# A change to a kernel

A Trainium2 kernel in raw Bass. Each change is traced through the code before it is run; then its result is given, and at the end why.

## The inputs

The reference program's inputs, by name, type and shape:

~~~text
x: float32 [4, 1024, 1024]
fside_BxSxS_0: float32 [4, 1024, 1024]
cond_512: float32 [4, 256]
L0_cond_w: float32 [1024]
L0_cond_u: float32 [1024]
L0_ffn_workspace: float32 [16, 1024]
L0_ffn_compete_w: float32 [16, 1024]
L0_ffn_compete_b: float32 [16]
L0_ffn_write_w: float32 [1024, 1024]
L0_ffn_write_b: float32 [1024]
L0_ffn_in_proj_w: float32 [3072, 1024]
L0_ffn_in_proj_b: float32 [3072]
L0_ffn_out_proj_w: float32 [1024, 1024]
L0_ffn_out_proj_b: float32 [1024]
L0_ffn_ig_w: float32 [1, 1024]
L0_ffn_ig_b: float32 [1]
L0_ffn_norm_pre_w: float32 [1024]
L0_ffn_norm_post_w: float32 [1024]
~~~

## The kernel

This version passes the check below. Parts that the changes do not touch are left out, as marked.

~~~python
import concourse.bass as bass
from concourse import mybir
from contextlib import ExitStack
fp32 = mybir.dt.float32
bf16 = mybir.dt.bfloat16
ALU = mybir.AluOpType
ACT = mybir.ActivationFunctionType
AXX = mybir.AxisListType.X
P = 128
B, T, C = 4, 1024, 1024
TD = 256
S, K = 16, 4
H = C // 64
NC = C // P
NT = B * NC
BS = B * S
HS = H * S
HP = H // 2
Q = 4
TQ = T // Q
EXP_CAP = 10686474581524.463
ER_CAP = 2.0 ** 62
BIG = 3.0e38
SCALE = 0.125
def wait(eng, sem, count):
    if not (isinstance(count, int) and count <= 0):
        eng.wait_ge(sem, count)
def exists(n):
    return not isinstance(n, int) or 0 <= n < NT
def over_tiles(eng, body, lag):
    fill = 4
    for n in range(fill):
        body(n, n % 2)
    with eng.Fori(fill // 2, NT // 2 - 1) as j:
        for p in range(2):
            body(j * 2 + p, p)
    for n in range(NT - 2, NT + lag):
        body(n, n % 2)
def build(nc, xT, kT, x, cond, w_cols, u_cols, work_t, cw_cols, npre_cols, cb_col, wr_T, wr_b, wq, wk_T,
          wv_T, bq_cols, bk_cols, bv_cols, wo_T, wo_b, npost, out):
    with ExitStack() as ctx:
        def sb(name, shape, dt=fp32):
            return ctx.enter_context(nc.sbuf_tensor(name, shape, dt))
        def sem(name):
            return ctx.enter_context(nc.semaphore(name))
        x0T_d = nc.dram_tensor("x0T_scratch", [NT, P, T], fp32).ap()
        x1T_d = nc.dram_tensor("x1T_scratch", [NT, P, C], fp32).ap()
        A_d = nc.dram_tensor("A_scratch", [B, HP, P, NC * 32], fp32).ap()
        Bm_d = nc.dram_tensor("B_scratch", [B, 2, P, C], fp32).ap()
        sb_d = nc.dram_tensor("score_bias_scratch", [B, HP, 32], fp32).ap()
        xres = sb("xres", [P, NT, NC, P])
        ident = sb("ident", [P, P])
        cwz = sb("cwz", [P, NC, 32])
        cws = sb("cws", [P, 2, 32])
        sumsq_w = sb("sumsq_w", [P, 32])
        fold = sb("fold", [P, S])
        rows = sb("rows", [P, P])
        ones_row, head0_row = rows[0:1, :], [rows[64:65, :], rows[96:97, :]]
        tiny = sb("tiny", [P, 4])
        decay = sb("decay", [P, B, NC])
        gain = sb("gain", [P, B, NC])
        ucol = sb("ucol", [P, NT])
        wcol = sb("wcol", [P, NT])
        small = sb("small", [P, 32])
        cbcol = sb("cbcol", [BS, 1])
        bqc = sb("bqc", [P, HP])
        bkc = sb("bkc", [P, HP])
        bvc = sb("bvc", [P, HP])
        nprec = sb("nprec", [P, NC])
        top8 = sb("top8", [BS, 24])
        hstat = sb("hstat", [P, 4])
        work = sb("work", [P, 18944])
        def cut(at, n):
            return work[:, at:at + n]
        banks = [ctx.enter_context(nc.psum_tensor(f"bank{i}", [P, 2 * 512], fp32)) for i in range(4)]
# ... lines 76 to 83 left out
        def csem(name):
            cond_sems.append(cond_ctx.enter_context(nc.semaphore(name)))
            return cond_sems[-1]
# ... lines 87 to 90 left out
        def constants_sp(sp):
            sp.dma_start(kbuf[0], kT[0, :, :]).then_inc(k_in[0], 16)
            sp.dma_start(condb.rearrange("p (b d) -> p b d", b=B),
                         cond.rearrange("(o b) d -> o b d", o=1).broadcast_to([P, B, TD])).then_inc(cin, 16)
            for dst, src in ((wcol[:], w_cols), (ucol[:], u_cols), (cwraw, cw_cols), (nprec[:], npre_cols),
                             (cbcol[:], cb_col), (bqc[:], bq_cols), (bkc[:], bk_cols), (bvc[:], bv_cols)):
# ... lines 97 to 110 left out
        def constants_dve(dve):
            n = [0]
            def step(ins):
                n[0] += 1
                ins.then_inc(c_dve, 1)
                dve.wait_ge(c_dve, n[0])
# ... lines 117 to 125 left out
            dve.wait_ge(cin, 9 * 16)
            step(nc.vector.tensor_reduce(small[:, 0:4], condb.rearrange("p (b d) -> p b d", b=B), AXX, ALU.add))
            step(nc.vector.tensor_tensor(cwz[:, :, 0:S], cwraw.rearrange("p (c s) -> p c s", c=NC),
                                         nprec[:].rearrange("p (c o) -> p c o", o=1).broadcast_to([P, NC, S]),
                                         ALU.mult))
            dve.wait_ge(c_act, 3)
            step(nc.vector.tensor_scalar(small[:, 8:12], small[:, 4:8], 1.0, None, ALU.add))
            step(nc.vector.reciprocal(small[:, 12:16], small[:, 8:12]))
            step(nc.vector.tensor_scalar(small[:, 16:20], small[:, 12:16], 0.5, 0.5, ALU.mult, ALU.add))
            step(nc.vector.tensor_scalar(small[:, 20:24], small[:, 12:16], 0.2, 0.8, ALU.mult, ALU.add))
            half = small[:, 16:20].rearrange("p (b o) -> p b o", o=1).broadcast_to([P, B, NC])
            g4 = small[:, 20:24].rearrange("p (b o) -> p b o", o=1).broadcast_to([P, B, NC])
            step(nc.vector.tensor_tensor(decay[:], wcol[:].rearrange("p (b c) -> p b c", b=B), half, ALU.mult))
            step(nc.vector.tensor_copy(gain[:], g4))
            step(nc.vector.memset(head0_row[1], 0.0))
            step(nc.vector.memset(head0_row[1].rearrange("o (b r) -> o b r", b=B)[:, :, 0:S], 1.0))
        def constants_act(act):
            act.wait_ge(cin, 9 * 16)
            nc.scalar.activation(wcol[:], wcol[:], ACT.Exp).then_inc(c_act, 1)
            act.wait_ge(c_act, 1)
            nc.scalar.activation(wcol[:], wcol[:], ACT.Exp, scale=-1.0).then_inc(c_act, 1)
            act.wait_ge(c_dve, 10)
            nc.scalar.activation(small[:, 4:8], small[:, 0:4], ACT.Exp, scale=-1.0).then_inc(c_act, 1)
# ... lines 149 to 159 left out
        lgacc = cut(17408, B * TQ).rearrange("p (b t) -> p b t", b=B)
        ps_num = banks[0:2]
        ps_nat = banks[2]
        ps_lg = banks[3]
        x0_out = csem("x0_out")
        ek_raw, eu_raw, er_raw = csem("ek_raw"), csem("eu_raw"), csem("er_raw")
# ... lines 166 to 172 left out
        with nc.Block() as block:
            @block.sync
            def _(sp):
                def body(n, p):
                    if exists(n + 1) and not (isinstance(n, int) and n == 0):
                        wait(sp, dv_used, n)
                        sp.dma_start(kbuf[1 - p], kT[n + 1, :, :]).then_inc(k_in[1 - p], 16)
                    if exists(n) and not (isinstance(n, int) and n == 0):
                        wait(sp, s_ok, n - 1)
                        sp.dma_start(rbuf[p], xT[n, :, :]).then_inc(r_in[p], 16)
                    if exists(n - 2):
                        wait(sp, x0_ok, n - 1)
                        sp.dma_start(x0T_d[n - 2, :, :], x0T).then_inc(x0_out, 16)
                constants_sp(sp)
                over_tiles(sp, body, 2)
                sp.wait_ge(x0_out, 16 * NT)
            @block.scalar
            def _(act):
                def exp_k(n, p):
                    wait(act, k_in[p], (n // 2 + 1) * 16)
                    wait(act, ek_ok, n)
                    nc.scalar.activation(ekr, kbuf[p], ACT.Exp).then_inc(ek_raw, 1)
                def exp_uk(n, p):
                    wait(act, delta_ok, n)
                    nc.scalar.activation(eur, kbuf[p], ACT.Exp, bias=ucol[:, bass.ds(n, 1)]).then_inc(eu_raw, 1)
                nc.scalar.preload_act_table_set("natural_log_exp_and_others")
                exp_k(0, 0)
                constants_act(act)
                exp_uk(0, 0)
                act.wait_ge(c_dve, 19)
                def body(n, p):
                    if exists(n - 1):
                        wait(act, er_ok, n)
                        nc.scalar.activation(rbuf[1 - p], rbuf[1 - p], ACT.Ln, bias=1.0).then_inc(l1_ok, 1)
                        wait(act, den_ok, n)
                        d = den[1 - p]
                        nc.scalar.activation(d, d, ACT.Relu, bias=tiny[:, 0:1]).then_inc(guard_ok, 1)
                        wait(act, guard_ok, n)
                        nc.scalar.activation(d, d, ACT.Ln, bias=tiny[:, 1:2]).then_inc(l2_ok, 1)
                    if exists(n):
                        wait(act, r_in[p], (n // 2 + 1) * 16)
                        nc.scalar.activation(rbuf[p], rbuf[p], ACT.Exp, scale=-1.0).then_inc(er_raw, 1)
                    if exists(n - 2):
                        wait(act, x0_ok, n - 1)
                        wait(act, lg_ok, n - 2)
                        nc.scalar.activation(sq, x0T, ACT.Square).then_inc(sq_ok, 1)
                        nc.scalar.activation(cws[:, p, :], cwz[:, (n - 2) % NC, :], ACT.Copy).then_inc(cws_ok, 1)
                    if exists(n + 1):
                        exp_k(n + 1, 1 - p)
                        exp_uk(n + 1, 1 - p)
                    if exists(n - 1):
                        wait(act, s_ok, n)
                        nc.scalar.activation(den[1 - p], den[1 - p], ACT.Exp, scale=-1.0).then_inc(y_ok, 1)
                    if exists(n - 2):
                        wait(act, lg_ok, n - 1)
                        nc.scalar.activation(lgacc[:, (n - 2) // NC, :], ps_lg[:, 0:TQ], ACT.Copy).then_inc(lg_add, 1)
                        wait(act, nat_ok, n - 1)
                        nc.scalar.activation(xres[:, n - 2, :, :].rearrange("p a c -> p (a c)"), ps_nat[:, :],
                                             ACT.Copy).then_inc(nat_ev, 1)
                over_tiles(act, body, 2)
            @block.vector
            def _(dve):
                constants_dve(dve)
                nc.vector.memset(lgacc, 0.0).then_inc(lg_zero, 1)
                def body(n, p):
                    if exists(n):
                        wait(dve, ek_raw, n + 1)
                        wait(dve, df_ok, n)
                        nc.vector.tensor_scalar(ek, ekr, EXP_CAP, None, ALU.min).then_inc(ek_ok, 1)
                    if exists(n - 1):
                        wait(dve, er_raw, n)
                        nc.vector.tensor_scalar(rbuf[1 - p], rbuf[1 - p], ER_CAP, None, ALU.min).then_inc(er_ok, 1)
                    if exists(n):
                        wait(dve, ek_ok, n + 1)
                        wait(dve, nb_ok, n)
                        nc.vector.tensor_tensor(ekv, ek, kbuf[p], ALU.mult).then_inc(ekv_ok, 1)
                        wait(dve, eu_raw, n + 1)
                        wait(dve, den_ok, n - 1)
                        nc.vector.scalar_tensor_tensor(delta[p], eur, EXP_CAP, ek, ALU.min, ALU.subtract)\
                            .then_inc(delta_ok, 1)
                    if exists(n - 2):
                        wait(dve, y_ok, n - 1)
                        wait(dve, num_ok, n - 1)
                        wait(dve, x0_out, (n - 2) * 16)
                        wait(dve, lg_ok, n - 2)
                        wait(dve, nat_ok, n - 2)
                        g = gain[:].rearrange("p b c -> p (b c)")[:, bass.ds(n - 2, 1)]
                        nc.vector.scalar_tensor_tensor(x0T, ps_num[p][:, :], g, den[p], ALU.mult, ALU.mult)\
                            .then_inc(x0_ok, 1)
                    if exists(n):
                        dec = decay[:].rearrange("p b c -> p (b c)")[:, bass.ds(n, 1)].broadcast_to([P, T])
                        wait(dve, sum1_ok, n)
                        nc.vector.tensor_tensor_scan(db[:, ::-1], dec, ek[:, ::-1], 0.0, ALU.mult, ALU.add)\
                            .then_inc(db_ok, 1)
                        wait(dve, x0_ok, n - 1)
                        nc.vector.tensor_tensor_scan(den[p], dec, ek, 0.0, ALU.mult, ALU.add).then_inc(df_ok, 1)
                        wait(dve, ekv_ok, n + 1)
                        wait(dve, num_ok, n)
                        nc.vector.tensor_tensor_scan(nf, dec, ekv, 0.0, ALU.mult, ALU.add).then_inc(nf_ok, 1)
                        nc.vector.tensor_tensor_scan(nb[:, ::-1], dec, ekv[:, ::-1], 0.0, ALU.mult, ALU.add)\
                            .then_inc(nb_ok, 1)
                over_tiles(dve, body, 3)
            @block.gpsimd
            def _(pool):
                constants_pool(pool)
                def body(n, p):
                    if exists(n):
                        wait(pool, delta_ok, n + 1)
                        nc.gpsimd.tensor_tensor(kbuf[p], delta[p], kbuf[p], ALU.mult).then_inc(dv_ok, 1)
                    if exists(n - 1):
                        wait(pool, l1_ok, n)
                        wait(pool, l2_ok, n)
                        nc.gpsimd.tensor_tensor(den[1 - p], den[1 - p], rbuf[1 - p], ALU.add).then_inc(s_ok, 1)
                    if exists(n):
                        wait(pool, df_ok, n + 1)
                        wait(pool, db_ok, n + 1)
                        nc.gpsimd.tensor_tensor(den[p], den[p], db, ALU.add).then_inc(sum1_ok, 1)
                        wait(pool, sum1_ok, n + 1)
                        nc.gpsimd.tensor_tensor(den[p], den[p], delta[p], ALU.add).then_inc(den_ok, 1)
                over_tiles(pool, body, 1)
            @block.tensor
            def _(pe):
                pe.wait_ge(c_id, 8)
                def body(n, p):
                    def numerator(v, have, used, k):
                        wait(pe, have, n + 1)
                        for h in range(2):
                            cols = slice(512 * h, 512 * h + 512)
                            last = nc.tensor.matmul(ps_num[p][:, cols], ident[:], v[:, cols], start=(k == 0),
                                                    stop=(k == 2), skip_group_check=True)
                        if used:
                            last.then_inc(used, 1)
                    if exists(n - 2):
                        wait(pe, x0_ok, n - 1)
                        wait(pe, nat_ev, n - 2)
                        for tc in range(NC):
                            last = nc.tensor.transpose(ps_nat[:, tc * P:(tc + 1) * P], x0T[:, tc * P:(tc + 1) * P],
                                                       ident[:])
                        last.then_inc(nat_ok, 1)
                    if exists(n):
                        numerator(kbuf[p], dv_ok, dv_used, 0)
                    if exists(n - 2):
                        wait(pe, sq_ok, n - 1)
                        wait(pe, cws_ok, n - 1)
                        if isinstance(n, int) and n == 2:
                            pe.wait_ge(lg_zero, 1)
                        wait(pe, lg_add, n - 2)
                        nc.tensor.matmul(ps_lg[:, 0:TQ], ident[:], lgacc[:, (n - 2) // NC, :], start=True,
                                         stop=False, skip_group_check=True)
                        for k, (w, v) in enumerate(((cws[:, p, :], x0T), (sumsq_w[:], sq))):
                            for q in range(Q):
                                last = nc.tensor.matmul(ps_lg[32 * q:32 * q + 32, 0:TQ], w,
                                                        v[:, q * TQ:(q + 1) * TQ], start=False, stop=(k == 1),
                                                        skip_group_check=True)
                        last.then_inc(lg_ok, 1)
                    if exists(n):
                        numerator(nf, nf_ok, None, 1)
                        numerator(nb, nb_ok, num_ok, 2)
                over_tiles(pe, body, 2)
        CH = C // 2
# ... lines 333 to 344 left out
        Bmat = [cut(at, 2048).rearrange("p (i x) -> p i x", i=2) for at in (14336, 0)]
        sbias = sb("sbias", [P, 2, HS])
        bias_in = [sem("score_bias_in_0"), sem("score_bias_in_1")]
        lognat = cut(16384, NC * BS).rearrange("p (t x) -> p t x", t=NC)
# ... lines 349 to 353 left out
        def stage_sem(held, name):
            if name not in held:
                held[name] = sem(name)
            return held[name]
        def load_bias(sp, t, b):
            wait(sp, bias_in[t], 16 * b)
            sp.dma_start(sbias[:, b % 2, :], sb_d[b:b + 1, :, :].rearrange("o h r -> o (h r)").broadcast_to([P, HS]))\
                .then_inc(bias_in[t], 16)
        xTb = [cut(at, 1024).rearrange("p (c t) -> p c t", c=NC) for at in (3072, 2048)]
        xT_in = [[sem(f"xT_in_{t}_even"), sem(f"xT_in_{t}_odd")] for t in range(2)]
        def load_x(sp, t, b, tc, m, p):
            if t == 0:
                src = x0T_d[b * NC:(b + 1) * NC, :, bass.ds(tc * P, P)].rearrange("c p t -> p c t")
            else:
                src = x1T_d[m, :, :].rearrange("p (c t) -> p c t", c=NC)
            sp.dma_start(xTb[p], src).then_inc(xT_in[t][p], 16)
        b_out = [[sem(f"B_out_{t}_{i}") for i in range(4)] for t in range(2)]
        def slot_of(i):
            k = i - HP
            return (k % 2, k // 2) if k < 6 else (k % 4, 0)
        def head(t):
            def hsem(name):
                return stage_sem(head_sems, f"head_{name}")
# ... lines 377 to 389 left out
            ss_ps, kn_ok, vn_ok, kt_ps, vt_ps = (hsem(x) for x in ("ssq_ps", "kk_nat", "vv_nat", "kkT_ps", "vvT_ps"))
            prod_ps, ev_a, ev_d, sb_ps, sb_ok = (hsem(x) for x in ("prod_ps", "ev_act", "ev_dve", "sb_ps", "sb"))
            psA, psB, psX, ps3 = banks[0], banks[1], banks[3], banks[2]
            psC, psK = ps3[:, 0:512], ps3[:, 512:1024]
            psW, psT = psB[:, 0:512], psB[:, 512:1024]
            def prod(i):
                return banks[(0, 3)[i % 2] if i < HP else (0, 3, 1, 2)[i % 4]]
            def wait_product(eng, i, copies=3):
                if i >= 0:
                    eng.wait_ge(ev_d if i % 2 else ev_a,
                                2 * (i // 2 + 1) if i < HP else HP + 3 * ((i - HP) // 2) + copies)
            def keep_warm(ps, n):
                for _ in range(n):
                    nc.tensor.matmul(ps[:, 0:512], ident[:], xres[:, 0, 0:4, :], start=True, stop=True)
            with nc.Block() as block:
                @block.sync
                def _(sp):
                    def piece(slot, w, i):
                        sp.dma_start(ring[slot], w[:, 4 * i:4 * i + 4, :]).then_inc(w_in[slot], 16)
                    piece(0, wr_T, 0)
                    piece(1, wr_T, 1)
                    if t == 0:
                        sp.wait_ge(lgt_ps, 1)
                        for h in range(2):
                            half = slice(CH * h, CH * h + CH)
                            sp.dma_start(obrow[h], wo_b[half].rearrange("(o c) -> o c", o=1)).then_inc(c_in, 16)
                            sp.dma_start(ws[64 * h:64 * h + 64, :], work_t[:, half]).then_inc(c_in, 16)
                        sp.dma_start(npb, npost.rearrange("(o c) -> o c", o=1).broadcast_to([P, C])).then_inc(c_in, 16)
                    for h in range(2):
                        sp.dma_start(wbb[64 * h:64 * h + 64, :], wr_b[CH * h:CH * h + CH]
                                     .rearrange("(o c) -> o c", o=1).broadcast_to([BS, CH])).then_inc(c_in, 16)
                    for slot, w, i, free, count in ((2, wk_T, 0, wt_ps, 1), (0, wk_T, 1, wr_ps, 1),
                                                    (1, wv_T, 0, wr_ps, 2), (2, wv_T, 1, kk_ps, 1),
                                                    (0, wq, 0, kk_ps, 2), (1, wq, 1, vv_ps, 1)):
                        sp.wait_ge(free, count)
                        piece(slot, w, i)
                    sp.wait_ge(sb_ok, 2)
                    for h in range(2):
                        sp.dma_start(sb_d[:, 4 * h:4 * h + 4, :].rearrange("(o b) h s -> o h b s", o=1),
                                     sbrow[h].rearrange("o (h b s) -> o h b s", h=4, b=B)).then_inc(st_s, 16)
                    for i in range(HP):
                        wait_product(sp, i)
                        sp.dma_start(A_d[2:B, i, :, :].rearrange("b p x -> p b x"),
                                     stageA[i % 4].rearrange("p (b x) -> p b x", b=2)).then_inc(st_a[i % 4], 16)
                        if i % 2:
                            sp.dma_start(ring[i // 4][:, i % 4 - 1:i % 4 + 1, :], wo_T[:, i - 1:i + 1, :])\
                                .then_inc(wo_in[i // 2], 16)
                    sp.wait_ge(st_s, 32)
                    load_bias(sp, t, 0)
                    for i in range(HP, 2 * HP):
                        k, r32 = (i - HP) // 4, (i - HP) % 4 * 32
                        wait_product(sp, i, 3 if slot_of(i)[1] else 1)
                        for b in range(2, B):
                            slot = slot_of(i)[0]
                            sp.dma_start(Bm_d[b, k, r32:r32 + 32, :], stageB[slot][32 * b - 64:32 * b - 32, :])\
                                .then_inc(b_out[t][slot], 16)
                        if i == HP + 3:
                            load_bias(sp, t, 1)
                            load_x(sp, t, 0, 0, 0, 0)
                    for i in range(4):
                        sp.wait_ge(st_a[i], 16 * 2)
                @block.tensor
                def _(pe):
# ... lines 453 to 490 left out
                    def unfold(ps, src, done):
                        for j in range(4):
                            last = nc.tensor.transpose(ps[:, j * P:(j + 1) * P], src[:, j * P:(j + 1) * P], ident[:])
                        last.then_inc(done, 1)
# ... lines 495 to 526 left out
                    for i in range(2 * HP):
                        hp, slot = i % HP, i % HP // 4
                        ps = prod(i)
                        if i < HP + 2:
                            wait_product(pe, i - 2)
                        elif i >= HP + 4:
                            wait_product(pe, i - 4)
                        if i < HP:
                            if i % 4 == 0:
                                pe.wait_ge(w_in[slot], 16 * 3)
                            for c in range(NC):
                                last = nc.tensor.matmul(ps[:, c * P:(c + 1) * P],
                                                        ring[slot][:, hp % 4, c * P:(c + 1) * P], kkz[:, hp, :, :],
                                                        start=True, stop=True)
                        else:
                            pe.wait_ge(vv_ok, 4)
                            if i % 2 == 0:
                                pe.wait_ge(wo_in[hp // 2], 16)
                            for h in range(2):
                                cols = slice(512 * h, 512 * h + 512)
                                last = nc.tensor.matmul(ps[:, cols], vvz[:, hp, :, :], ring[slot][:, hp % 4, cols],
                                                        start=True, stop=(hp > 0))
                                if hp == 0:
                                    last = nc.tensor.matmul(ps[:, cols], head0_row[h], obrow[h],
                                                            start=False, stop=True)
                        last.then_inc(prod_ps, 1)
                    wait_product(pe, 2 * HP - 4)
                    keep_warm(prod(2 * HP - 4), 3)
                def copy_product(eng, copy, i):
                    eng.wait_ge(prod_ps, i + 1)
                    done, ps = ev_d if i % 2 else ev_a, prod(i)
                    if i < HP:
                        new = ps[:, :].rearrange("p (c b r) -> p b c r", c=NC, b=B)
                        copy(Amat[:, :, i, :].rearrange("p b (c r) -> p b c r", c=NC), new[:, 0:2, :, :])\
                            .then_inc(done, 1)
                        wait(eng, st_a[i % 4], 16 * (i // 4))
                        copy(stageA[i % 4].rearrange("p (b c r) -> p b c r", b=2, c=NC), new[:, 2:B, :, :])\
                            .then_inc(done, 1)
                    else:
                        k, r32 = (i - HP) // 4, (i - HP) % 4 * 32
                        slot, held = slot_of(i)
                        if not held:
                            copy(stageB[slot], ps[64:P, :]).then_inc(done, 1)
                        for b in range(2):
                            if i < HP + 2:
                                for j in (2 * b, 2 * b + 1):
                                    eng.wait_ge(st_a[j], 16 * 2)
                            copy(Bmat[k][r32:r32 + 32, b, :], ps[32 * b:32 * b + 32, :]).then_inc(done, 1)
                        if held:
                            eng.wait_ge(b_out[t][slot], 32 * held)
                            copy(stageB[slot], ps[64:P, :]).then_inc(done, 1)
                @block.gpsimd
                def _(pool):
                    for s in cond_sems if t == 0 else tail_sems.values():
                        pool.sem_clear(s)
                @block.scalar
                def _(act):
                    nc.scalar.preload_act_table_set("natural_log_exp_and_others")
                    if t == 0:
                        act.wait_ge(lgt_ps, 1)
                        ss = psA[:, :].rearrange("p (g q r) -> p g q r", g=2 * B, q=Q)[:, :, :, S]
                        sm = small[:].rearrange("p (g q) -> p g q", g=2 * B)
                        nc.scalar.activation(sm, ss, ACT.Ln, bias=tiny[:, 2:3], scale=1.0 / C).then_inc(nat_ln, 1)
                        act.wait_ge(nat_ln, 1)
                        nc.scalar.activation(small[:], small[:], ACT.Exp, scale=-0.5).then_inc(nat_rstd, 1)
                    act.wait_ge(lgT_ps, 1)
                    nc.scalar.activation(lgT[0:BS, 0:T], psB[0:BS, :], ACT.Identity, bias=cbcol[:]).then_inc(lgT_ok, 1)
                    act.wait_ge(sel_ok, 2)
                    nc.scalar.activation(top8[:, 16:20], top8[:, 0:4], ACT.Exp, bias=top8[:, 20:21],
                                         accum_out=top8[:, 21:22]).then_inc(e4_ok, 1)
                    nc.scalar.activation(ew[0:BS, :], lgT[0:BS, 0:T], ACT.Exp, bias=top8[:, 20:21]).then_inc(e_ok, 1)
                    act.wait_ge(xb_ps, 1)
                    nc.scalar.activation(Xb[:, 0:512], psX[:, 0:512], ACT.Copy).then_inc(xb_a, 1)
                    act.wait_ge(t2_ok, 1)
                    nc.scalar.activation(nat[0], tsum, ACT.Square, accum_out=hstat[:, 0:1]).then_inc(ssq_ok, 1)
                    act.wait_ge(ss_ps, 1)
                    nc.scalar.activation(hstat[:, 1:2], psT[:, 0:1], ACT.Ln, bias=tiny[:, 2:3], scale=1.0 / C)\
                        .then_inc(ln_ok, 1)
                    act.wait_ge(ln_ok, 1)
                    nc.scalar.activation(hstat[:, 2:3], hstat[:, 1:2], ACT.Exp, scale=-0.5).then_inc(rs_ok, 1)
                    act.wait_ge(kk_ps, 2)
                    nc.scalar.activation(nat[0], psK, ACT.Copy).then_inc(kn_ok, 1)
                    act.wait_ge(vv_ps, 2)
                    nc.scalar.activation(nat[1], psC, ACT.Copy).then_inc(vn_ok, 1)
                    for i in range(0, 16, 2):
                        copy_product(act, lambda o, x: nc.scalar.activation(o, x, ACT.Copy), i)
                @block.vector
                def _(dve):
                    nc.vector.memset(WTz, 0.0).then_inc(wtz0, 1)
                    nc.vector.memset(lgT[0:BS, T:T + 4], BIG).then_inc(wtz0, 1)
                    if t == 0:
                        dve.wait_ge(nat_rstd, 1)
                        for b in range(B):
                            src = psA[:, b * 256:(b + 1) * 256].rearrange("p (h q r) -> p h q r", h=2, q=Q)
                            rst = small[:, b * 8:(b + 1) * 8].rearrange("p (h q o) -> p h q o", h=2, o=1)
                            dst = lognat[:, :, b * S:(b + 1) * S].rearrange("p (q h) s -> p h q s", h=2)
                            nc.vector.tensor_tensor(dst, src[:, :, :, 0:S], rst.broadcast_to([P, 2, Q, S]),
                                                    ALU.mult).then_inc(lognat_ok, 1)
                    dve.wait_ge(lgT_ok, 1)
                    nc.vector.max(top8[:, 0:8], lgT[0:BS, 0:T]).then_inc(dtop, 1)
                    dve.wait_ge(dtop, 1)
                    nc.vector.tensor_copy(top8[:, 8:12], top8[:, 0:4]).then_inc(sel_ok, 1)
                    nc.vector.tensor_scalar(top8[:, 20:21], top8[:, 0:1], -1.0, None, ALU.mult).then_inc(sel_ok, 1)
                    dve.wait_ge(sel_ok, 1)
                    dve.wait_ge(wtz0, 2)
                    nc.vector.match_replace(repl[0:BS, 0:T + 4], top8[:, 8:16], lgT[0:BS, 0:T + 4], -BIG)\
                        .then_inc(repl_ok, 1)
                    dve.wait_ge(repl_ok, 1)
                    nc.vector.tensor_tensor(repl[0:BS, 0:T], repl[0:BS, 0:T], lgT[0:BS, 0:T], ALU.not_equal)\
                        .then_inc(mask_ok, 1)
                    dve.wait_ge(e4_ok, 1)
                    nc.vector.reciprocal(top8[:, 22:23], top8[:, 21:22]).then_inc(mask_ok, 1)
                    dve.wait_ge(mask_ok, 2)
                    dve.wait_ge(e_ok, 1)
                    nc.vector.scalar_tensor_tensor(ew[0:BS, :], repl[0:BS, 0:T], top8[:, 22:23], ew[0:BS, :],
                                                   ALU.mult, ALU.mult).then_inc(w_ok, 1)
                    dve.wait_ge(wt_ps, 1)
                    nc.vector.tensor_copy(WTz[:, :, :, 0:S], psC.rearrange("p (t b s) -> p t b s", t=NC, b=B))\
                        .then_inc(wtz_ok, 1)
                    dve.wait_ge(c_in, 16 * (7 if t == 0 else 2))
                    nc.vector.tensor_tensor(wbb, wbb, ws, ALU.add).then_inc(t1_ok, 1)
                    dve.wait_ge(xb_ps, 1)
                    nc.vector.tensor_copy(Xb[:, 512:1024], psX[:, 512:1024]).then_inc(xb_d, 1)
                    dve.wait_ge(xbt_ps, 1)
                    nc.vector.tensor_copy(XbT.rearrange("p c (b s) -> p c b s", b=B),
                                          psA[:, :].rearrange("p (c b r) -> p c b r", c=NC, b=B)[:, :, :, 0:S])\
                        .then_inc(xbt_ok, 1)
                    nc.vector.memset(cut(8192, 2048), 0.0).then_inc(kz, 1)
                    dve.wait_ge(wr_ps, 2)
                    dve.wait_ge(t1_ok, 1)
                    nc.vector.tensor_tensor(tsum, psW, wbb, ALU.add).then_inc(t2_ok, 1)
                    dve.wait_ge(rs_ok, 1)
                    for h in range(2):
                        rows = slice(64 * h, 64 * h + 64)
                        nc.vector.scalar_tensor_tensor(ws[rows, :], tsum[rows, :], hstat[rows, 2:3],
                                                       npb[rows, CH * h:CH * h + CH], ALU.mult, ALU.mult)\
                            .then_inc(ws_ok, 1)
                    dve.wait_ge(wst_ps, 1)
                    nc.vector.tensor_copy(wsT.rearrange("p (h j) x -> p j h x", h=2),
                                          psC.rearrange("p (j h x) -> p j h x", j=4, h=2)).then_inc(wsT_ok, 1)
                    dve.wait_ge(kz, 1)
                    for ps, z, bias, have, done in ((psT, kkz, bkc, kt_ps, kk_ok), (psW, vvz, bvc, vt_ps, vv_ok)):
                        dve.wait_ge(have, 1)
                        for h in range(2):
                            for e in range(2):
                                rows = slice(64 * e, 64 * e + 64)
                                nc.vector.tensor_tensor(
                                    z[rows, 4 * h:4 * h + 4, :, S * e:S * e + S],
                                    ps[rows, :].rearrange("p (j g b s) -> p j g b s", j=4, g=2, b=B)[:, :, h, :, :],
                                    bias[rows, 4 * h:4 * h + 4].rearrange("p (h o i) -> p h o i", o=1, i=1)
                                    .broadcast_to([64, 4, B, S]), ALU.add).then_inc(done, 1)
                        if z is kkz:
                            dve.wait_ge(sb_ps, 1)
                            for h in range(2):
                                nc.vector.tensor_copy(sbrow[h], psK[32 * h:32 * h + 1, :]).then_inc(sb_ok, 1)
                    for i in range(1, 16, 2):
                        copy_product(dve, nc.vector.tensor_copy, i)
        x1s = [cut(4096 + 1024 * i, 1024) for i in (0, 1)]
        y = cut(6144, C)
        sc = [cut(7168 + 256 * i, 256) for i in (0, 1)]
        att, attT = cut(7680, 256), cut(7936, 256)
        x1T, lp = cut(8192, C), cut(9216, P)
        xo = [cut(8192, C), cut(9216, C)]
        junks = [cut(9344, 512).bitcast(bf16), cut(16384, 512).bitcast(bf16)]
        stat = sb("stat", [P, 8])
        mx, den16 = sb("mx", [P, H]), sb("den16", [P, H])
        def tail(t):
            first = t == 0
            junk = junks[t]
            def tsem(name):
                return stage_sem(tail_sems, f"tail_{name}")
            x1_out, xo_in = (
                [tsem(f"{v}_even"), tsem(f"{v}_odd")] for v in ("x1_out", "xo_in"))
            sc_ps, mx_ok, sub_ok, e_ok, sum_ok, rc_ok, att_ok = (
                tsem(v) for v in ("scores_ps", "max", "sub", "exp", "sum", "rcp", "att"))
            bias_ok, mat_in = tsem("bias"), tsem("matrices_in")
            at_ps, at_ev, o_ps, y_ok, ssq_ok, ln_ok, rs_ok, x1_ok = (
                tsem(v) for v in ("attT_ps", "attT", "out_ps", "y", "ssq", "ln", "rstd", "x1"))
            saved = tsem("x1_saved")
            if first:
                x1T_out, xt_ps, xt_ev, ssq2_ok, ln2_ok, rs2_ok, l_ps, lp_ok, l2_ps, l_ok = (
                    tsem(v) for v in ("x1T_out", "x1T_ps", "x1T", "ssq2", "ln2", "rstd2", "l_ps", "lp",
                                      "l2_ps", "logits"))
            else:
                fin = tsem("final")
            def wait_Bm(eng):
                for k in range(4):
                    eng.wait_ge(b_out[t][k], 32 * (3, 3, 1, 1)[k])
            ps_s = [banks[0][:, 0:256], banks[0][:, 512:768]]
            ps_at, ps_l = banks[1][:, 0:256], banks[1][:, 512:640]
            ps_l2 = banks[1][:, 640:656]
            ps_o, ps_x = banks[2], banks[3]
            with nc.Block() as block:
                @block.sync
                def _(sp):
                    def store(m, p):
                        if first:
                            wait(sp, xt_ev, m + 1)
                            sp.dma_start(x1T_d[m, :, :], x1T).then_inc(x1T_out, 16)
                        else:
                            wait(sp, fin, m + 1)
                            sp.dma_start(out[m, :, :], x1s[p]).then_inc(x1_out[p], 16)
                    def load_residual(m, p):
                        if not first:
                            wait(sp, fin, m - 1)
                            sp.dma_start(xo[p], x[m, :, :]).then_inc(xo_in[p], 16)
                    def step(b, tc, m, p):
                        if not (isinstance(m, int) and m == 0):
                            wait(sp, sc_ps, m - 1)
                            load_x(sp, t, b, tc, m, p)
                        if exists(m - 4):
                            store(m - 4, p)
                        if exists(m - 2):
                            load_residual(m - 2, p)
                    wait_Bm(sp)
                    for b in range(B):
                        if b == 0:
                            for tc in range(4):
                                step(0, tc, tc, tc % 2)
                        else:
                            with sp.Fori(0, 2) as j:
                                for p in range(2):
                                    step(b, j * 2 + p, j * 2 + (b * NC + p), p)
                        for tc in range(4, NC):
                            if 2 <= b + 1 < B:
                                i, part = (b + 1) % 2, tc % 2
                                if tc == 4:
                                    wait(sp, o_ps, NC * b)
                                    wait(sp, mat_in, 64 * (b - 1))
                                if tc < 6:
                                    sp.dma_start(Amat[:, i, 4 * part:4 * part + 4, :],
                                                 A_d[b + 1, 4 * part:4 * part + 4, :, :].rearrange("h p x -> p h x"))\
                                        .then_inc(mat_in, 16)
                                else:
                                    sp.dma_start(Bmat[part][:, i, :], Bm_d[b + 1, part, :, :]).then_inc(mat_in, 16)
                            step(b, tc, b * NC + tc, tc % 2)
                        if 2 <= b + 1 < B:
                            sp.wait_ge(mat_in, 64 * b)
                            load_bias(sp, t, b + 1)
                    for m in range(NT - 4, NT):
                        store(m, m % 2)
                        if m + 2 < NT:
                            load_residual(m + 2, m % 2)
                    if first:
                        sp.wait_ge(x1T_out, 16 * NT)
                    else:
                        for p in range(2):
                            sp.wait_ge(x1_out[p], 16 * NT // 2)
                @block.tensor
                def _(pe):
                    def scores(m, p, part):
                        i = m // NC % 2
                        if part == 0:
                            wait(pe, bias_in[t], (m // NC + 1) * 16)
                            wait(pe, xT_in[t][p], (m // 2 + 1) * 16)
                            wait(pe, bias_ok, m - 1)
                        for c in range(4 * part, 4 * part + 4):
                            last = nc.tensor.matmul(ps_s[p], xTb[p][:, c, :], Amat[:, i, :, c * 32:c * 32 + 32],
                                                    start=(c == 0), stop=(c == NC - 1))
                        if part == 1:
                            last.then_inc(sc_ps, 1)
                    def body(m, p):
                        if exists(m + 1):
                            scores(m + 1, 1 - p, 0)
                        if exists(m):
                            wait(pe, att_ok, m + 1)
                            wait(pe, at_ev, m)
                            for k in range(2):
                                last = nc.tensor.transpose(ps_at[:, k * P:(k + 1) * P], att[:, k * P:(k + 1) * P],
                                                           ident[:])
                            last.then_inc(at_ps, 1)
                        if exists(m + 1):
                            scores(m + 1, 1 - p, 1)
                        if exists(m):
                            i = m // NC % 2
                            wait(pe, at_ev, m + 1)
                            wait(pe, y_ok, m)
                            for k in range(2):
                                for h in range(2):
                                    cols = slice(512 * h, 512 * h + 512)
                                    last = nc.tensor.matmul(ps_o[:, cols], attT[:, k * P:(k + 1) * P],
                                                            Bmat[k][:, i, cols], start=(k == 0), stop=(k == 1),
                                                            skip_group_check=True)
                            last.then_inc(o_ps, 1)
                        if first and exists(m - 2):
                            wait(pe, xt_ev, m - 1)
                            wait(pe, l_ok, m - 2)
                            for c in range(NC):
                                q = c % Q
                                last = nc.tensor.matmul(ps_l[32 * q:32 * q + 32, :], cwz[:, c, :],
                                                        x1T[:, c * P:(c + 1) * P], start=(c < Q), stop=(c >= Q),
                                                        skip_group_check=True)
                            last.then_inc(l_ps, 1)
                        if first and exists(m - 1):
                            wait(pe, x1_ok, m)
                            for c in range(NC):
                                last = nc.tensor.transpose(ps_x[:, c * P:(c + 1) * P],
                                                           x1s[1 - p][:, c * P:(c + 1) * P], ident[:])
                            last.then_inc(xt_ps, 1)
                        if first and exists(m - 2):
                            wait(pe, lp_ok, m - 1)
                            nc.tensor.matmul(ps_l2, lp, fold[:], start=True, stop=True).then_inc(l2_ps, 1)
                    scores(0, 0, 0)
                    scores(0, 0, 1)
                    over_tiles(pe, body, 2 if first else 0)
                @block.vector
                def _(dve):
                    def submax(m, p):
                        s3 = sc[p].rearrange("p (h s) -> p h s", h=H)
                        wait(dve, sc_ps, m + 1)
                        wait(dve, bias_in[t], (m // NC + 1) * 16)
                        nc.vector.tensor_tensor(sc[p], ps_s[p], sbias[:, m // NC % 2, :], ALU.add)\
                            .then_inc(bias_ok, 1)
                        wait(dve, bias_ok, m + 1)
                        nc.vector.tensor_reduce(mx[:], s3, AXX, ALU.max).then_inc(mx_ok, 1)
                        wait(dve, mx_ok, m + 1)
                        nc.vector.tensor_tensor(s3, s3,
                                                mx[:].rearrange("p (h o) -> p h o", o=1).broadcast_to([P, H, S]),
                                                ALU.subtract).then_inc(sub_ok, 1)
                    def body(m, p):
                        if exists(m):
                            e3 = sc[p].rearrange("p (h s) -> p h s", h=H)
                            wait(dve, e_ok, m + 1)
                            nc.vector.tensor_reduce(den16[:], e3, AXX, ALU.add).then_inc(sum_ok, 1)
                            wait(dve, sum_ok, m + 1)
                            nc.vector.reciprocal(den16[:], den16[:]).then_inc(rc_ok, 1)
                            wait(dve, rc_ok, m + 1)
                            wait(dve, at_ps, m)
                            nc.vector.tensor_tensor(att.rearrange("p (h s) -> p h s", h=H), e3,
                                                    den16[:].rearrange("p (h o) -> p h o", o=1)
                                                    .broadcast_to([P, H, S]), ALU.mult).then_inc(att_ok, 1)
                        if first and exists(m - 3):
                            n = m - 3
                            wait(dve, l2_ps, m - 2)
                            wait(dve, rs2_ok, m - 2)
                            nc.vector.tensor_scalar(lognat[:, n % NC, bass.ds(n // NC * S, S)], ps_l2,
                                                    stat2[1 - p][:, 2:3],
                                                    None, ALU.mult).then_inc(l_ok, 1)
                        if exists(m - 1):
                            n = m - 1
                            wait(dve, o_ps, m)
                            wait(dve, x1_ok, m - 1)
                            nc.vector.tensor_tensor(y.rearrange("p (c x) -> p c x", c=NC),
                                                    ps_o[:, :].rearrange("p (c x) -> p c x", c=NC),
                                                    xres[:, bass.ds(n // NC * NC, NC), n % NC, :],
                                                    ALU.add).then_inc(y_ok, 1)
                        if exists(m + 1):
                            submax(m + 1, 1 - p)
                        if exists(m - 1):
                            wait(dve, rs_ok, m)
                            if not first:
                                wait(dve, x1_out[1 - p], (m - 1) // 2 * 16)
                            else:
                                wait(dve, saved, m - 2)
                                wait(dve, xt_ps, m - 2)
                                wait(dve, ssq2_ok, m - 2)
                            nc.vector.scalar_tensor_tensor(x1s[1 - p], y, stat[:, 2:3], npb, ALU.mult, ALU.mult)\
                                .then_inc(x1_ok, 1)
                    submax(0, 0)
                    over_tiles(dve, body, 3 if first else 1)
                @block.scalar
                def _(act):
                    nc.scalar.preload_act_table_set("natural_log_exp_and_others")
                    def expo(m, p):
                        wait(act, sub_ok, m + 1)
                        nc.scalar.activation(sc[p], sc[p], ACT.Exp, scale=SCALE).then_inc(e_ok, 1)
                    def body(m, p):
                        if exists(m):
                            wait(act, at_ps, m + 1)
                            wait(act, o_ps, m)
                            nc.scalar.activation(attT, ps_at, ACT.Copy).then_inc(at_ev, 1)
                        if exists(m - 1):
                            wait(act, y_ok, m)
                            nc.scalar.activation(junk, y, ACT.Square, accum_out=stat[:, 0:1]).then_inc(ssq_ok, 1)
                            wait(act, ssq_ok, m)
                            nc.scalar.activation(stat[:, 1:2], stat[:, 0:1], ACT.Ln, bias=tiny[:, 2:3],
                                                 scale=1.0 / C).then_inc(ln_ok, 1)
                            wait(act, ln_ok, m)
                            nc.scalar.activation(stat[:, 2:3], stat[:, 1:2], ACT.Exp, scale=-0.5).then_inc(rs_ok, 1)
                        if exists(m + 1):
                            expo(m + 1, 1 - p)
                        if first and exists(m - 2):
                            wait(act, l_ps, m - 1)
                            nc.scalar.activation(lp, ps_l, ACT.Copy).then_inc(lp_ok, 1)
                        if first and exists(m - 1):
                            q = stat2[1 - p]
                            wait(act, x1_ok, m)
                            wait(act, l_ok, m - 2)
                            nc.scalar.activation(junk, x1s[1 - p], ACT.Square, accum_out=q[:, 0:1])\
                                .then_inc(ssq2_ok, 1)
                            wait(act, ssq2_ok, m)
                            nc.scalar.activation(q[:, 1:2], q[:, 0:1], ACT.Ln, bias=tiny[:, 2:3],
                                                 scale=1.0 / C).then_inc(ln2_ok, 1)
                            wait(act, ln2_ok, m)
                            nc.scalar.activation(q[:, 2:3], q[:, 1:2], ACT.Exp, scale=-0.5).then_inc(rs2_ok, 1)
                            wait(act, xt_ps, m)
                            wait(act, l_ps, m - 1)
                            wait(act, x1T_out, (m - 1) * 16)
                            nc.scalar.activation(x1T, ps_x[:, :], ACT.Copy).then_inc(xt_ev, 1)
                    expo(0, 0)
                    if first:
                        wait_Bm(act)
                    over_tiles(act, body, 2 if first else 1)
                if first:
                    @block.gpsimd
                    def _(pool):
                        for s in head_sems.values():
                            pool.sem_clear(s)
                        def body(m, p):
                            wait(pool, x1_ok, m + 1)
                            nc.gpsimd.tensor_copy(xres[:, bass.ds(m // NC * NC, NC), m % NC, :],
                                                  x1s[p].rearrange("p (c x) -> p c x", c=NC)).then_inc(saved, 1)
                        over_tiles(pool, body, 0)
                else:
                    @block.gpsimd
                    def _(pool):
                        def body(m, p):
                            wait(pool, x1_ok, m + 1)
                            wait(pool, xo_in[p], (m // 2 + 1) * 16)
                            nc.gpsimd.tensor_tensor(x1s[p], x1s[p], xo[p], ALU.add).then_inc(fin, 1)
                        over_tiles(pool, body, 0)
        stat2 = [sb("stat_even", [P, 4]), sb("stat_odd", [P, 4])]
        for t in range(2):
            head(t)
            if t == 0:
                cond_ctx.close()
            tail(t)
def kernel(**inputs):
    import numpy as np
    import concourse.bacc as bacc
    from concourse.bass_utils import run_bass_kernel_spmd
    i = {k: np.asarray(v) for k, v in inputs.items()}
    def cols(v, rep=1):
        return np.tile(v.reshape(-1, P).T, (1, rep))
    def chunked(w):
        return w.reshape(-1, P, w.shape[1]).transpose(1, 0, 2)
    ipw, ipb = i["L0_ffn_in_proj_w"], i["L0_ffn_in_proj_b"]
    arrays = {
        "xT": i["x"].transpose(0, 2, 1).reshape(NT, P, T),
        "kT": i["fside_BxSxS_0"].transpose(0, 2, 1).reshape(NT, P, T),
        "x_nat": i["x"].reshape(NT, P, C),
        "cond": i["cond_512"],
        "w_cols": cols(i["L0_cond_w"], B),
        "u_cols": cols(i["L0_cond_u"], B),
        "workspace": np.tile(i["L0_ffn_workspace"], (B, 1)),
        "cw_cols": chunked(i["L0_ffn_compete_w"].T).reshape(P, NC * S),
        "npre_cols": cols(i["L0_ffn_norm_pre_w"]),
        "cb_col": np.tile(i["L0_ffn_compete_b"], B).reshape(BS, 1),
        "wr_T": chunked(i["L0_ffn_write_w"].T),
        "wr_b": i["L0_ffn_write_b"],
        "wq": chunked(ipw[:C]),
        "wk_T": chunked(ipw[C:2 * C].T),
        "wv_T": chunked(ipw[2 * C:].T),
        "bq_cols": cols(ipb[:C]),
        "bk_cols": cols(ipb[C:2 * C]),
        "bv_cols": cols(ipb[2 * C:]),
        "wo_T": chunked(i["L0_ffn_out_proj_w"].T),
        "wo_b": i["L0_ffn_out_proj_b"],
        "npost": i["L0_ffn_norm_post_w"],
    }
    nc = bacc.Bacc("TRN2", target_bir_lowering=False, num_devices=1)
    fed, args = {}, []
    for name, a in arrays.items():
        a = np.ascontiguousarray(a)
        fed[f"in_{name}"] = a
        args.append(nc.dram_tensor(f"in_{name}", a.shape, mybir.dt.from_np(a.dtype), kind="ExternalInput").ap())
    args.append(nc.dram_tensor("out_0", [NT, P, C], fp32, kind="ExternalOutput").ap())
    build(nc, *args)
    r = run_bass_kernel_spmd(nc, [fed], core_ids=[0])
    return r.results[0]["out_0"].reshape(B, T, C)
~~~

## The check

Each version is built for the chip and then run in the instruction-level simulator with its race detector on. The run must end, and the outputs must be finite and agree with the reference within bounds. A version can fail by a data race, a semaphore race, a deadlock, NaN or inf, wrong values, a read of memory that it has not written, or a refusal by the build. The simulator fills memory that was never written with NaN and refuses most reads of bytes that still belong to an earlier tile. The race detector takes semaphore waits and drains, with what follows from them, as order. Queue order serves between TensorE's matmuls and transposes, except in the row-tile case below; on another engine it does not order a compute instruction's write after an earlier compute instruction's read, whatever the distance. It also counts as data races, when nothing orders them, two engines on one PSUM bank and 32-partition quadrant, reads included; two matmuls from different row tiles of one tiling mode into one bank and quadrant; and two Pool instructions in which different Q7 cores both read or both write the same 16 partitions, the cores being counted from each operand's start partition. A wait on an engine's compute instruction covers its earlier compute instructions. Most reads of SBUF or PSUM bytes last written under another tensor's name are refused, padding included.

## Change 1, to the kernel above

~~~diff
--- before.py
+++ after.py
@@ -689,7 +689,7 @@
         xo = [cut(8192, C), cut(9216, C)]
         junks = [cut(9344, 512).bitcast(bf16), cut(16384, 512).bitcast(bf16)]
         stat = sb("stat", [P, 8])
-        mx, den16 = sb("mx", [P, H]), sb("den16", [P, H])
+        den16 = sb("den16", [P, H])
         def tail(t):
             first = t == 0
             junk = junks[t]
@@ -715,6 +715,7 @@
             ps_s = [banks[0][:, 0:256], banks[0][:, 512:768]]
             ps_at, ps_l = banks[1][:, 0:256], banks[1][:, 512:640]
             ps_l2 = banks[1][:, 640:656]
+            rden, pmax = banks[0][:, 256:272], banks[0][:, 272:288]
             ps_o, ps_x = banks[2], banks[3]
             with nc.Block() as block:
                 @block.sync
@@ -838,10 +839,10 @@
                         nc.vector.tensor_tensor(sc[p], ps_s[p], sbias[:, m // NC % 2, :], ALU.add)\
                             .then_inc(bias_ok, 1)
                         wait(dve, bias_ok, m + 1)
-                        nc.vector.tensor_reduce(mx[:], s3, AXX, ALU.max).then_inc(mx_ok, 1)
+                        nc.vector.tensor_reduce(pmax, s3, AXX, ALU.max).then_inc(mx_ok, 1)
                         wait(dve, mx_ok, m + 1)
                         nc.vector.tensor_tensor(s3, s3,
-                                                mx[:].rearrange("p (h o) -> p h o", o=1).broadcast_to([P, H, S]),
+                                                pmax.rearrange("p (h o) -> p h o", o=1).broadcast_to([P, H, S]),
                                                 ALU.subtract).then_inc(sub_ok, 1)
                     def body(m, p):
                         if exists(m):
@@ -849,11 +850,11 @@
                             wait(dve, e_ok, m + 1)
                             nc.vector.tensor_reduce(den16[:], e3, AXX, ALU.add).then_inc(sum_ok, 1)
                             wait(dve, sum_ok, m + 1)
-                            nc.vector.reciprocal(den16[:], den16[:]).then_inc(rc_ok, 1)
+                            nc.vector.reciprocal(rden, den16[:]).then_inc(rc_ok, 1)
                             wait(dve, rc_ok, m + 1)
                             wait(dve, at_ps, m)
                             nc.vector.tensor_tensor(att.rearrange("p (h s) -> p h s", h=H), e3,
-                                                    den16[:].rearrange("p (h o) -> p h o", o=1)
+                                                    rden.rearrange("p (h o) -> p h o", o=1)
                                                     .broadcast_to([P, H, S]), ALU.mult).then_inc(att_ok, 1)
                         if first and exists(m - 3):
                             n = m - 3
~~~

### Trace

1. The hunks, in order.
 - `mx` disappears from SBUF; `den16` stays, `[P, 16]`.
 - `rden` and `pmax` become `banks[0][:, 256:272]` and `banks[0][:, 272:288]`, fp32 in PSUM.
 - `submax`: the max reduce writes `pmax`, and the subtract reads it broadcast.
 - `body`: the reciprocal writes `rden`, and the `att` multiply reads it broadcast.
 - No semaphore, wait or count changes.

2. Placement. `banks[0]` is `[P, 1024]` fp32, 4096 bytes per partition, so two 2 KiB banks. Columns 0..511 are its low bank and 512..1023 its high bank. `ps_s[0]` is columns 0:256, low bank. `ps_s[1]` is columns 512:768, high bank. `rden` (bytes 1024..1087) and `pmax` (1088..1151) both sit in the low bank, beside the even tiles' scores. All four quadrants are used by both sides. No bytes overlap.

3. Are the operands legal? VectorE writes fp32 to PSUM, at 4-byte aligned starts. The subtract takes `s3` from SBUF and `pmax` from PSUM; the multiply takes `e3` from SBUF and `rden` from PSUM. That is one PSUM tensor input each, the most the Trainium skill's PSUM page allows. The reduce and the reciprocal read SBUF. Legal.

4. Who writes the bytes before the first read? `pmax` is written by the reduce, with `wait(dve, mx_ok, m + 1)` ahead of the subtract. `rden` is written by the reciprocal, with `wait(dve, rc_ok, m + 1)` ahead of the multiply. Both go under the `banks[0]` tensor. A later `start=True` matmul clears only `has_written` bits and leaves the bytes, so values survive it. Within VectorE, reuse is also covered: the waits between reduce, subtract, exp, sum and multiply advance past the earlier reader. For example, `e_ok` of tile m follows `sub_ok` of tile m, and is waited on before the next `submax` writes `pmax`.

5. Does the low bank meet TensorE? Trip 0: `scores(0, 0, ·)` writes the low bank, then `sc_ps` = 1. `submax(0, 0)` waits for `sc_ps` 1, so its `pmax` write follows. TensorE body(0) issues `scores(1, 1, 0)`, which goes to the high bank. `rden` of tile 0 and its read also meet only high-bank matmuls, because TensorE reaches body(1) after `wait(pe, att_ok, 1)`. Tile 0 is clean.

6. Trip 1. TensorE in body(0) finishes `scores(1, 1, 1)`, making `sc_ps` 2, then runs the output matmuls after `at_ev` 1. Body(1) opens with `scores(2, 0, 0)`: `bias_in[t]` 16, `xT_in[t][0]` 32, and `wait(pe, bias_ok, m - 1)` with m = 2, thus `bias_ok` >= 1. It writes `ps_s[0]`, low bank.
 VectorE in body(0), after the multiply that makes `att_ok` 1, runs `submax(1, 1)`: it waits for `sc_ps` 2, adds into `sc[1]` (making `bias_ok` 2), then the reduce writes `pmax` in the low bank and the subtract reads it.

7. Does anything order those two? TensorE's latest VectorE knowledge before `scores(2, 0, 0)` is `att_ok` >= 1, which precedes `submax(1, 1)`. The output matmuls add `y_ok` >= 0, nothing. The `xTb[0]` load for tile 2 waits only for `sc_ps` >= 1. In the other direction, `submax(1, 1)` needs `sc_ps` 2, which precedes `scores(2, 0, 0)`; it does not wait for `sc_ps` 3. The previous layout needed no more, since `mx` lay in SBUF and the bias add read the other bank. Now the VectorE write and read stand unordered against the TensorE writes in one bank and quadrant.

8. The same test for `rden`. In VectorE body(1), the reciprocal waits for `sum_ok` 2, which comes from `e_ok` 2 and the exp of tile 1. TensorE's part 0 of tile 2 is issued before `wait(pe, att_ok, 2)`. The `rden` write and the multiply's read are therefore also unordered with `scores(2, 0, 0)`. Part 1 is issued after `att_ok` 2, so it is ordered against tile 1's `rden`.

9. Middle and last trips. For m = 16, `scores(16, 0, 0)` waits for `bias_ok` 15 and earlier `att_ok` 15, while `submax(15, 1)` writes `pmax`: the same gap. For m = 30 it recurs against tile 15's counterpart, tile 29. In the tail trip, TensorE body(31) has no scores. Both passes of `tail` carry it.

10. Weighing. Values and progress look unaffected: the bytes are disjoint and no wait changed. What remains is a PSUM bank conflict between VectorE on `pmax`/`rden` and TensorE on even-tile scores, which no semaphore separates; the PSUM page asks for ordering by bank and quadrant, not by address. The check counts it as a data race. The omitted lines cannot add a wait between these printed instructions. The forecast is a data race, first at `scores(2, 0, 0)` against tile 1's `pmax` in `tail(0)`.

Verdict before the run: it fails with a data race (chance of passing: 3 in 100).

### Result

The version failed with a data race.

~~~text
PsumBankConflict: PSUM bank conflict (core 0): DVE WRITE(bank0) and the earlier PE WRITE(bank0) both use PSUM bank 0, partitions 0-31, and nothing orders them: the earlier instruction is PE instruction #1070 and engine DVE is only synchronized with PE instructions through #1062.
Prior Instruction I-2039 :  PE Matmult out=[dt.float32@bank0_set:[[1024, 128], [1, 256]]] in=[dt.float32@work_set+10336:[[18944, 128], [256, 8], [1, 32]], dt.float32@work_set+3456:[[18944, 128], [1, 128]]] start_tensor_calc=False stop_tensor_calc=False tile_size=(128, 128) tile_position=(0, 0) 
Current Instruction I-2552 : DVE TensorReduce wait:S[tail_bias]>=2 out=[dt.float32@bank0_set+272:[[1024, 128], [1, 16]]] in=[dt.float32@work_set+7424:[[18944, 128], [16, 16], [1, 16]]] op=AluOpType.max axis=AxisListType.X  update:S[tail_max]++1
~~~

## Trying a fix

Steps 6 and 7 found this. PE #1070 is the fourth matmul of `scores(2, 0, 0)`, eight past #1062, where `sc_ps` 2 leaves VectorE; the reduce waiting for `tail_bias` 2 is tile 1's, at column 272. Parity slots give each tile's `pmax` and `rden` its own scores' bank.

~~~diff
--- before.py
+++ after.py
@@ -716,5 +716,6 @@
             ps_at, ps_l = banks[1][:, 0:256], banks[1][:, 512:640]
             ps_l2 = banks[1][:, 640:656]
-            rden, pmax = banks[0][:, 256:272], banks[0][:, 272:288]
+            rden = [banks[0][:, 256:272], banks[0][:, 768:784]]
+            pmax = [banks[0][:, 272:288], banks[0][:, 784:800]]
             ps_o, ps_x = banks[2], banks[3]
             with nc.Block() as block:
@@ -840,8 +841,8 @@
                             .then_inc(bias_ok, 1)
                         wait(dve, bias_ok, m + 1)
-                        nc.vector.tensor_reduce(pmax, s3, AXX, ALU.max).then_inc(mx_ok, 1)
+                        nc.vector.tensor_reduce(pmax[p], s3, AXX, ALU.max).then_inc(mx_ok, 1)
                         wait(dve, mx_ok, m + 1)
                         nc.vector.tensor_tensor(s3, s3,
-                                                pmax.rearrange("p (h o) -> p h o", o=1).broadcast_to([P, H, S]),
+                                                pmax[p].rearrange("p (h o) -> p h o", o=1).broadcast_to([P, H, S]),
                                                 ALU.subtract).then_inc(sub_ok, 1)
                     def body(m, p):
@@ -851,9 +852,9 @@
                             nc.vector.tensor_reduce(den16[:], e3, AXX, ALU.add).then_inc(sum_ok, 1)
                             wait(dve, sum_ok, m + 1)
-                            nc.vector.reciprocal(rden, den16[:]).then_inc(rc_ok, 1)
+                            nc.vector.reciprocal(rden[p], den16[:]).then_inc(rc_ok, 1)
                             wait(dve, rc_ok, m + 1)
                             wait(dve, at_ps, m)
                             nc.vector.tensor_tensor(att.rearrange("p (h s) -> p h s", h=H), e3,
-                                                    rden.rearrange("p (h o) -> p h o", o=1)
+                                                    rden[p].rearrange("p (h o) -> p h o", o=1)
                                                     .broadcast_to([P, H, S]), ALU.mult).then_inc(att_ok, 1)
                         if first and exists(m - 3):
~~~

VectorE touches tile m's bank only after `sc_ps` m + 1. TensorE returns to that bank with `scores(m + 2, p, 0)`, after `att_ok` m + 1, which covers tile m's multiply and its earlier subtract. Tile m + 1 uses the other bank. No count or wait changes, and columns 768:800 of `banks[0]` are free in `tail`. The remaining risk, a second fault hidden behind the first, looks small. Chance of passing: 94 in 100.

The patched version passed the check.

The run confirms that the parity slots close the reported conflict, and it shows no second fault; the patched version was not run on a chip. By the code this cures the fault with no added wait, at the price of 32 more PSUM columns. `pmax` and `rden` both stay in PSUM as the change wanted. No run tested the `rden` half alone; its conflict in step 8 was never reported.

## Why change 1 failed

The deciding rule, in the check and on the Trainium skill's PSUM page, is ordering by bank and quadrant, not by address. In the first kernel `mx` and the reciprocal in `den16` lay in SBUF, and the odd tile's bias add read the bank that the next even tile's scores leave alone.

A chip would be harmed when the two overlap: the PSUM page measures error 1004, and colliding VectorE writes mostly dropped.

The trace in hindsight. Steps 6 and 7 decided it, and they hold. That the reported pair lies in `tail(0)`, as step 10 forecast, is only likely, since the message does not name the pass.

Step 9 is false for `pmax` in `tail(0)`. There TensorE body(14) waits for `x1_ok` >= 14, which VectorE raises in its body(14) after `submax(15, 1)`, so `scores(16, 0, 0)` is ordered after that `pmax` write and read; m = 30 is the same. In `tail(0)` only tile 1's `pmax` is exposed, because TensorE body(0) has no `x1_ok` wait. In `tail(1)` TensorE never waits for `x1_ok`, so the `pmax` gap recurs as step 9 says.

Step 8's second conflict, the odd tile's `rden` against part 0 of the next even tile's scores, follows from the code but was not reported. The patched version lacks it, because an odd tile's `rden[p]` lies in the other bank.

To carry over. When a temporary moves from SBUF into spare PSUM columns, find every access by another engine, reads included, to that 2 KiB bank in the same 32-partition quadrants, also in work prefetched for the next tile, and check that waits order each pair in one direction.
